# A change to a kernel

A Trainium2 kernel in raw Bass. Each change is traced through the code before it is run; then its result is given, and at the end why.

## The inputs

From the reference program:

~~~python
kernel_name = 'mk_conv_preact_d2_conv_nchw384_r2_38612b'
~~~

The reference program's inputs, by name, type and shape:

~~~text
x: float32 [4, 192, 32, 32]
L0_conv_ln_w: float32 [48]
L0_conv_ln_b: float32 [48]
L0_conv_w_qkv: float32 [80, 48]
L0_conv_bn1_g: float32 [80]
L0_conv_bn1_b: float32 [80]
L0_conv_bn1_m: float32 [80]
L0_conv_bn1_v: float32 [80]
L0_conv_w_proj: float32 [192, 192]
L0_conv_bn2_g: float32 [192]
L0_conv_bn2_b: float32 [192]
L0_conv_bn2_m: float32 [192]
L0_conv_bn2_v: float32 [192]
L1_conv_temperature: float32 [8, 1, 1]
L1_conv_qkv_w: float32 [576, 192]
L1_conv_proj_w: float32 [192, 192]
L1_conv_proj_b: float32 [192]
L1_conv_dw1_w: float32 [192, 192, 1, 1]
L1_conv_dw1_b: float32 [192]
L1_conv_dw2_w: float32 [192, 1, 3, 3]
L1_conv_dw2_b: float32 [192]
L1_conv_cp_in_w: float32 [32, 192, 1, 1]
L1_conv_cp_in_b: float32 [32]
L1_conv_ci1_w: float32 [32, 32, 1, 1]
L1_conv_ci1_b: float32 [32]
L1_conv_ci2a_w: float32 [32, 1, 3, 3]
L1_conv_ci2a_b: float32 [32]
L1_conv_ci2b_w: float32 [32, 1, 7, 7]
L1_conv_ci2b_b: float32 [32]
L1_conv_ci2c_w: float32 [32, 32, 1, 1]
L1_conv_ci2c_b: float32 [32]
L1_conv_cp_out_w: float32 [192, 32, 1, 1]
L1_conv_cp_out_b: float32 [192]
L1_conv_sp_in_w: float32 [96, 192, 1, 1]
L1_conv_sp_in_b: float32 [96]
L1_conv_sp_dw_w: float32 [96, 1, 3, 3]
L1_conv_sp_dw_b: float32 [96]
L1_conv_sp_out_w: float32 [192, 48, 1, 1]
L1_conv_sp_out_b: float32 [192]
~~~

## The kernel

This version passes the check below. Parts that the changes do not touch are left out, as marked.

~~~python
from contextlib import ExitStack
import numpy as np
import concourse.bass as bass
from concourse import mybir
F32 = mybir.dt.float32
F32R = mybir.dt.float32r
ALU = mybir.AluOpType
ACT = mybir.ActivationFunctionType
AX_X = mybir.AxisListType.X
B, C, HH, WW = 4, 192, 32, 32
N = HH * WW
P = 128
CH = C // 2
GROUP = C // 32
PD, QK = 48, 16
QKV = 2 * QK + PD
NKT = N // P
HB = N // 2
QB = N // 4
C6 = C // 6
# ... lines 21 to 25 left out
SP2 = 64
SPN = SP2 + PD
CB = C - P
# ... lines 29 to 59 left out
SLOT1, TURN1 = (0, 1, 1, 1), (0, 0, 1, 2)
SLOTF, TURNF = (0, 0, 0, 0), (0, 1, 2, 3)
SLOT2, TURN2 = (0, 0, 0, 1), (0, 1, 2, 0)
# ... lines 63 to 67 left out
    def of(self, b):
        return self.sems[self.slot[b]]
class Tiles:
    pass
def build(nc, x, params, out):
    with ExitStack() as ctx:
        def sb(name, shape, dt=F32, on=ctx):
            return on.enter_context(nc.sbuf_tensor(name, shape, dt))
# ... lines 76 to 82 left out
        def chain1(name, *counts):
            return chain(name, SLOT1, TURN1, counts)
        def chainf(name, *counts):
            return chain(name, SLOTF, TURNF, counts)
        def chain2(name, *counts):
            return chain(name, SLOT2, TURN2, counts)
# ... lines 89 to 94 left out
        def par(name):
            parts, off, cols = AT[name]
            return wt[0:parts, off:off + cols]
# ... lines 98 to 102 left out
        ident, ones = par("ident"), par("ones")
# ... lines 104 to 118 left out
        v1w = sb("v1w", [SPN + 1, 2, PD + 1])
        gav = sb("gav", [P, 2, 2, P])
# ... lines 121 to 135 left out
        wq = sb("wq", [P, 2, 2 * C])
        wspi = sb("wspi", [P, 2, SPN])
        wspoB = sb("wspoB", [SPN, 2, CB])
        wpr = sb("wpr", [P, 2, C])
        wp2 = sb("wp2", [P, C])
        wp2B = sb("wp2B", [P, 2 * P])
        wc1 = sb("wc1", [P, C])
        wc1B = sb("wc1B", [P, 2 * P])
        wph = sb("wph", [P, C])
        wphB = sb("wphB", [P, 2 * P])
# ... lines 146 to 180 left out
        def front_tiles():
            t = Tiles()
            t.xT = sb("xT", [P, NKT, C])
            t.prd = t.xT[:].rearrange("p t c -> p (t c)")[:, 0:4 * C].rearrange("p (v c) -> p v c", v=2)
            t.gram = sb("gram", [P, 2, C])
            t.tu = sb("tu", [P, 2, 2 * C])
# ... lines 187 to 193 stand in the diff
            t.ssum = sb("ssum", [CH, 2])
            t.srec = sb("srec", [CH, 2])
# ... lines 196 to 227 left out
        one, back = [], []
        with ExitStack() as early:
            one.append(block1_tiles(0, early))
        front = front_tiles()
# ... lines 232 to 237 left out
        front.cpA = sb("cpA", [P, PW, PW])
        front.cpB = sb("cpB", [P, BH, PW])
        pair = [pair_tiles(i) for i in range(2)]
# ... lines 241 to 243 left out
        one[0].scoreT_ps, one[1].scoreT_ps = psR, psA
        one[0].cen_ps, one[1].cen_ps = psR[:, 0:HB], psA[:, 0:HB]
        one[0].row_ps, one[1].row_ps = psR[:, HB:N], psO
        one[0].max_ps, one[1].max_ps = psR, psA
        one[0].den_ps, one[1].den_ps = psR[:, 0:HB], psA[:, 0:HB]
        one[0].y_ps, one[1].y_ps = psR, psA
        one[0].yB_ps, one[1].yB_ps = psS, psO
        one[0].gm_ps, one[1].gm_ps = (psS, psS), (psO, psO)
        one[0].o_ps, one[1].o_ps = psS, psO
        back[0].R = [psR[:, 0:HB], psR[:, HB:N], psS[:]]
        back[1].R = [psA[:, 0:HB], psA[:, HB:N], psO[:]]
        TAIL = (2, 0, 1)
# ... lines 256 to 259 left out
        s_zf = sem("front_borders_zeroed")
# ... lines 261 to 267 left out
        s_su, s_su2 = sem("setup_vector_steps"), sem("setup2_vector_steps")
# ... lines 269 to 275 stand in the diff
        gst1, gmm1 = chain1("block1_out_stats", 6, 4)
        xa_s, sq_s, rb_s, qk_s, qm_s, ex_s, oc_s = chain1("block1_scalar_steps", 2, 1, 1, 2, 2, NKT, 1)
        xm_s, = chain1("relu_normed", 2)
# ... lines 279 to 285 stand in the diff
        (tpa_s, t4_s, ue_s, gt_s, ae_s) = chain2("back_scalar_steps", 2, 1, 4, 2, 3)
        rn_s, = chainf("inverse_norms", 1)
        tpd_s, = chain2("t_shifted_copies", 32)
        ud_s, = chain2("ci2a_shifted_copies", 48)
        X_s, = chainf("normed2", 2)
        c1_s, = chainf("conv1_products", 2)
        spi_s, spo_s = chain2("spatial_products", 2, 2)
# ... lines 293 to 303 left out
        def rows(n):
            return slice(n * CB, (n + 1) * CB)
        def packed(g):
            return slice(g * SP2, g * SP2 + 2 + 3 * QK)
        def thirds(t):
            return t.rearrange("p (g r) -> p g r", g=2)[:, :, 2:2 + 3 * QK].rearrange("p g (j c) -> p g j c", j=3)
        n_vec, n_w3 = 16 * 4, 16 * 12
        n_zf, n_zb = 8, 9
        block = ctx.enter_context(nc.Block())
        @block.sync
        def _(sp):
            def twice(src):
                return src.unsqueeze(0).broadcast_to([2] + list(src.shape))
# ... lines 317 to 321 left out
            def load_x(b):
                xb = x[b].rearrange("h c n -> (h c) n")
                sp.dma_start(wide(xs[b]), xb[0:P, :]).then_inc(x_in[b][0], 16)
                for n in range(2):
                    sp.dma_start(xs[b][rows(n), 2, :], xb[P:C, n * HB:(n + 1) * HB]).then_inc(x_in[b][1], 16)
# ... lines 327 to 330 left out
            def load_biases():
# ... lines 332 to 335 left out
                sp.dma_start(bcp[:],
                             bias.unsqueeze(0).broadcast_to([4, C6, 1])).then_inc(s_w3, 16)
# ... lines 338 to 351 left out
            def store(c):
# ... lines 353 to 357 left out
                for n in range(2):
                    sp.dma_start(ob[P:C, n * HB:(n + 1) * HB], xs[c][rows(n), 2, :]).then_inc(s_out[c], 16)
# ... lines 360 to 380 left out
                sp.wait_ge(s_out[b], 16 * 4)
# ... lines 382 to 387 stand in the diff
                mm(psA[0:QKV, 0:PD + 1], par("wqkvT"), lnmat[:], start=True, stop=True).then_inc(s_pe, 1)
# ... lines 389 to 400 left out
            def setup2():
# ... lines 402 to 404 left out
                wv, wd = par2("wv"), par2("wdw1T")
# ... lines 406 to 411 left out
                mm(psA[:, N - 8:N - 7], par("ci2cT_rep"), par("b_ci2b"), start=True, stop=True).then_inc(s_pe, 1)
            def setup2_proj():
                pe.wait_ge(s_su2, 6)
# ... lines 415 to 423 left out
            def group_means(i, b):
                s, ps = stats[i][b], one[SLOT1[b]].gm_ps[i]
# ... lines 426 to 429 left out
                    pe.wait_ge(*gmm[1](b - 1, 1))
# ... lines 431 to 451 stand in the diff
                    for n in range(2):
                        last = mm(ps[rows(n), t * P:(t + 1) * P],
                                  s.rT[:, 2 * t + n:2 * t + n + 1].broadcast_to([P, SP2]), ident,
                                  start=True, stop=True)
                return last
            def rstd_rows(b):
                s = one[SLOT1[b]]
                pe.wait_ge(*rT_s(b, 1))
                spread(s, s.row_ps).then_inc(rbp_s.of(b), 1)
            def q_product(b):
                s = one[SLOT1[b]]
                pe.wait_ge(*xn_s(b, 1))
                if b == 1:
                    pe.wait_ge(*nm_s(0, NKT))
# ... lines 466 to 469 left out
            def k_product(b):
                s = one[SLOT1[b]]
                pe.wait_ge(*xn_s(b, 1))
                if b == 1:
                    pe.wait_ge(s_su2, 7)
# ... lines 475 to 478 left out
            def v_product(b):
# ... lines 480 to 482 left out
                if b >= 2:
# ... lines 484 to 491 stand in the diff
                if j == 0:
# ... lines 493 to 509 left out
            def max_rows(b):
                s = one[SLOT1[b]]
                pe.wait_ge(*nm_s(b, NKT + 3))
# ... lines 513 to 515 left out
            def scores_t(b, t):
# ... lines 517 to 521 left out
                ps = s.scoreT_ps
# ... lines 523 to 526 left out
            def pv(b, t):
# ... lines 528 to 531 left out
                for n in range(2):
                    last = mm(s.o_ps[rows(n), :], s.vt[:, t, :], s.pT[t % 2][:, n * HB:(n + 1) * HB],
                              start=(t == 0), stop=(t == NKT - 1))
                last.then_inc(pvd_s.of(b), 1)
            def denominators(b):
# ... lines 537 to 564 stand in the diff
                    pe.wait_ge(s_su2, 8)
                    pe.wait_ge(*nm_s(1, NKT))
                else:
                    pe.wait_ge(*mce_s(c - 1, 3))
# ... lines 569 to 584 stand in the diff
                    last = nc.tensor.transpose(front.F[(1, 0, 1)[k]][:, j * P:(j + 1) * P], pair[c % 2].X[:, k, j * P:(j + 1) * P], ident)
                last.then_inc(xtp_s.of(c), 1)
# ... lines 587 to 593 stand in the diff
                              start=(k < 2), stop=(k >= NKT - 2))
                last.then_inc(gp_s.of(c), 1)
# ... lines 596 to 602 stand in the diff
                last.then_inc(tup_s.of(c), 1)
            def head_scores(c):
# ... lines 605 to 624 stand in the diff
                for h in range(2):
                    last = nc.tensor.transpose(front.F[1][0:CH, h * CH:(h + 1) * CH], front.se[:, h, :], ident[0:CH, 0:CH])
                last.then_inc(at_s.of(c), 1)
            def attn_weights(c):
# ... lines 629 to 638 stand in the diff
                                  start=True, stop=True)
                last.then_inc(mp_s.of(c), 1)
            def t_weights(c):
# ... lines 642 to 648 stand in the diff
                                  start=(h == 0), stop=(h == 1))
                last.then_inc(mp_s.of(c), 1)
            def t_product(c):
                t = back[SLOT2[c]]
                pe.wait_ge(s_zb[SLOT2[c]], n_zb)
                if TURN2[c]:
                    pe.wait_ge(*oo_s(c - 1, 3))
                pe.wait_ge(*mte_s(c, 4))
# ... lines 657 to 660 left out
                for q in range(4):
                    last = mm(t.R[0][q * C6:(q + 1) * C6, 0:QB], pair[c % 2].wmc[:, 1 + q // 2, :],
                              pair[c % 2].X[:, 2, (q % 2) * QB:(q % 2 + 1) * QB], start=False, stop=True)
                last.then_inc(tt_s.of(c), 1)
# ... lines 665 to 671 stand in the diff
                pe.wait_ge(*tpd_s(c, 32))
                w = par("w_ci2a").rearrange("p (y o) -> p y o", y=3)
# ... lines 674 to 678 left out
                last.then_inc(ca_s.of(c), 1)
            def ci2b(c, dy):
# ... lines 681 to 692 left out
                if dy == 6:
                    last.then_inc(cb_s.of(c), 1)
            def map_mean(c):
# ... lines 696 to 716 stand in the diff
                for n in range(2):
                    p = slice(n * SP2, n * SP2 + PD)
                    last = mm(t.R[1 + n], par2("w_spo")[p, n, 0:P], t.gmul[p, :], start=True, stop=True)
                last.then_inc(spo_s.of(c), 1)
# ... lines 721 to 735 stand in the diff
                           start=False, stop=False, skip_group_check=True)
                for n in range(2):
# ... lines 738 to 771 stand in the diff
                mm(bank[:, 0:QB], ident, wt[:, 0:QB], start=True, stop=True)
# ... lines 773 to 873 left out
            scores_t(1, 2)
# ... lines 875 to 881 stand in the diff
            scores_t(1, 5)
# ... lines 883 to 886 left out
            scores_t(1, 7)
# ... lines 888 to 899 stand in the diff
            fill_first()
# ... lines 901 to 918 left out
            norms(0)
# ... lines 920 to 936 stand in the diff
            transpose_x(1, 1)
# ... lines 938 to 974 left out
            pv(2, 7)
# ... lines 976 to 997 stand in the diff
            ci1_product(1)
# ... lines 999 to 1021 left out
            map_mean(1)
# ... lines 1023 to 1030 stand in the diff
            pv(3, 0)
            scores_t(3, 2)
# ... lines 1033 to 1041 left out
            scores_t(3, 7)
            pv(3, 6)
# ... lines 1044 to 1055 stand in the diff
            fill_last()
            fill_last()
# ... lines 1058 to 1062 left out
            fill_last()
            attn_weights(2)
# ... lines 1065 to 1072 stand in the diff
            ci2a(2)
            gram_x(3)
# ... lines 1075 to 1081 left out
            sp_out_a(2)
            ci2b(2, 4)
# ... lines 1084 to 1090 stand in the diff
            map_mean(2)
            t_product(3)
# ... lines 1093 to 1100 left out
            fill_end()
            fill_end()
# ... lines 1103 to 1112 stand in the diff
            ci2b(3, 3)
            ci2b(3, 4)
            sp_out_a(3)
            ci2b(3, 5)
            ci2b(3, 6)
            map_mean(3)
# ... lines 1119 to 1128 stand in the diff
            def setup_zeros():
                v.memset(gav[:], 0.0).then_inc(s_mem, 1)
                v.memset(wl[:], 0.0).then_inc(s_mem, 1)
                v.memset(one[0].xa[:], 0.0).then_inc(s_mem, 1)
# ... lines 1133 to 1137 left out
            def setup_ln():
                dve.wait_ge(s_w1, 16)
                v.tensor_scalar(var1[:], bn1[:, 3:4], EPS, None, ALU.add).then_inc(s_su, 1)
                v.tensor_scalar(lnmat[:, 0:PD], ident[0:PD, 0:PD], par("ln_w"), None, ALU.mult).then_inc(s_ln, 1)
# ... lines 1142 to 1268 left out
            def group_stats(i, b):
                s, g, ps = stats[i][b], gmm[i], one[SLOT1[b]].gm_ps[i]
# ... lines 1271 to 1320 left out
            def split_max(b):
                s = one[SLOT1[b]]
                dve.wait_ge(*nm_s(b, NKT))
# ... lines 1324 to 1328 left out
                dve.wait_ge(*nm_s(b, NKT + 2))
                v.tensor_tensor(s.nmr[:, :, 1], s.nm[:], s.nmr[:, :, 0].bitcast(F32), ALU.subtract).then_inc(nm_s.of(b), 1)
            def inverse_denominators(b):
                s = one[SLOT1[b]]
                dve.wait_ge(*dn_s(b, 1))
                v.reciprocal(s.rT[:], s.den_ps[:, 0:NKT]).then_inc(dr_s.of(b), 1)
            def attn_relu(b):
                s = one[SLOT1[b]]
                dve.wait_ge(*db_s(b, 1))
                dve.wait_ge(*xm_s(b, 2))
                for n in range(2):
                    p = slice(n * SP2, n * SP2 + PD)
                    v.scalar_tensor_tensor(s.xm[0:PD, n, :], s.osb[p, :], 0.0, s.row_ps[p, :],
# ... lines 1342 to 1348 stand in the diff
                else:
                    v.scalar_tensor_tensor(xs[b][:, 2, :], s.yB_ps[:, 0:HB], bias2[:, 1:2], xs[b][:, 2, :],
                                           ALU.add, ALU.add).then_inc(x2_s.of(b), 1)
            def normed(c):
# ... lines 1353 to 1359 stand in the diff
                dve.wait_ge(*gp_s(c, k + 1))
                v.tensor_copy(front.gram[:, k, :], front.F[k][:, 0:C]).then_inc(ge_s.of(c), 1)
            def times_w(c):
                dve.wait_ge(*tue_s(c, 2))
                v.tensor_tensor(front.prd, front.tu[:], wq[:], ALU.mult).then_inc(prd_s.of(c), 1)
            def clamp_norms(c):
                dve.wait_ge(*kn_s(c, 1))
                v.tensor_scalar(front.nrm[:], front.F[1][0:CH, 0:4], 1e-24, None, ALU.max).then_inc(nrm_s.of(c), 1)
            def inverse_norms(c):
# ... lines 1369 to 1372 left out
                v.tensor_tensor(front.rq[:], front.rn[:, 0:2], par("temp"), ALU.mult).then_inc(sm_s.of(c), 1)
            def scaled_scores(c):
# ... lines 1375 to 1384 left out
                v.tensor_reduce(front.smx[:], front.dk[:], AX_X, ALU.max, negate=True).then_inc(sm_s.of(c), 1)
# ... lines 1386 to 1458 left out
            def gate_attended(c, k):
                t = back[SLOT2[c]]
                dve.wait_ge(*ae_s(c, k + 1))
# ... lines 1462 to 1464 left out
            def merge(c, k):
# ... lines 1466 to 1468 left out
                dve.wait_ge(*uu_s(c, k + 1))
                v.scalar_tensor_tensor(t.uu[:, k, :], pair[c % 2].cx[:, k, :], t.gate2[:, k // 2:k // 2 + 1], t.uu[:, k, :],
# ... lines 1471 to 1477 stand in the diff
            setup_ln()
# ... lines 1479 to 1810 left out
        def _(act):
            a = nc.scalar.activation
            ID = ACT.Identity
            def load_small():
                act.wait_ge(s_mem, 1)
                act.dma_start(gav[0:CH, 0, 0, 0:CH], dram("gavg")[0:CH, 0:CH]).then_inc(s_gav, 16)
# ... lines 1817 to 1819 left out
                act.dma_start(rawb[:], params[P - CH:CH, off:off + cols].unsqueeze(0).broadcast_to([2, CB, cols])).then_inc(s_vec, 16)
                act.dma_start(bn2h[:].rearrange("p f h -> p (f h)"), dram("bn2")[0:CH, :]).then_inc(s_vec, 16)
            def setup_ln():
                act.wait_ge(s_w1, 16)
                a(lnmat[:, PD:PD + 1], par("ln_b"), ID).then_inc(s_ln, 1)
            def zero(o, done):
# ... lines 1826 to 1828 left out
                a(o, one_col.broadcast_to(list(o.shape)), ID, scale=0.0).then_inc(done, 1)
            def zero_front(k):
                e = PW - 1
                if k == 0:
                    act.wait_ge(s_w1, 16)
                zero((front.cpA[:, 0:PW:e, :], front.cpA[:, 1:e, 0:PW:e],
                      front.cpB[:, 0:BH:BH - 1, :], front.cpB[:, 1:BH - 1, 0:PW:e],
                      pair[0].wmtB[:, P:2 * P], pair[1].wmtB[:, P:2 * P], pair[0].wmc[:], pair[1].wmc[:])[k], s_zf)
            def zero_back(i, k):
                t = back[i]
                tp = t.tp[:].rearrange("p (y x) -> p y x", x=PW)
                up = t.up[:].rearrange("p (y x) -> p y x", x=UW)
# ... lines 1841 to 1856 left out
            def squares(b):
                s = one[SLOT1[b]]
                act.wait_ge(*xc_s(b, 1))
                a(s.sq[:], s.cen_ps[0:SPN, :], ACT.Square).then_inc(sq_s.of(b), 1)
# ... lines 1861 to 1879 left out
            def max_copy(b):
                s = one[SLOT1[b]]
                act.wait_ge(*tm_s(b, 1))
                for g in range(2):
                    a(s.qs[g * SP2:g * SP2 + 2, :], s.max_ps[0:2, g * HB:(g + 1) * HB], ACT.Copy).then_inc(qm_s.of(b), 1)
            def exps(b, t):
                s = one[SLOT1[b]]
                act.wait_ge(*st_s(b, t + 1))
                if t >= 2:
                    act.wait_ge(*pvd_s(b, t - 1))
                a(s.pT[t % 2][:], s.scoreT_ps[:], ACT.Exp).then_inc(ex_s.of(b), 1)
            def attn_out(b):
                s = one[SLOT1[b]]
                act.wait_ge(*pvd_s(b, NKT))
                a(s.osb[:], s.o_ps[:], ACT.Copy).then_inc(oc_s.of(b), 1)
            def normed2(c):
# ... lines 1896 to 1902 stand in the diff
                    act.wait_ge(*cv_s(c - 1, 16))
                act.wait_ge(*c1_s(c, k // 2 + 1))
                img = front.F[k % 2].rearrange("p (y x) -> p y x", x=WW)
# ... lines 1906 to 1909 left out
                a(front.cpB[0:CB, 17:18, 1:1 + WW], img[CB:P, 0:1, :], ID, bias=bdw1[CB:P, 1:2]).then_inc(ce_s.of(c), 1)
                a(front.cpB[CB:P, 0:1, 1:1 + WW], img[0:CB, 15:16, :], ID, bias=bdw1[0:CB, 1:2]).then_inc(ce_s.of(c), 1)
            def conv2_first(c, k):
                if c >= 2:
                    act.wait_ge(*zz_s(c - 2, 3))
# ... lines 1915 to 1918 left out
            def copy_xT(c, k):
                act.wait_ge(*xtp_s(c, k + 1))
                ps = front.F[(1, 0, 1)[k]]
# ... lines 1922 to 1927 left out
                a(o, i, ACT.Copy).then_inc(xte_s.of(c), 1)
            def copy_tu(c, k):
                act.wait_ge(*tup_s(c, k + 1))
                a(front.tu[:, k, :], front.F[k][:, 0:2 * C], ACT.Copy).then_inc(tue_s.of(c), 1)
            def copy_k_norms(c):
                act.wait_ge(*kr_s(c, 1))
                a(front.rk[:], front.F[1][0:CH, 0:2 * CH].rearrange("p (h c) -> p h c", h=2), ACT.Copy).then_inc(rk_s.of(c), 1)
            def head_exps(c):
                act.wait_ge(*sm_s(c, 5))
                for h in range(2):
                    a(front.se[:, h, :], front.dk[:, h, :], ACT.Exp, bias=front.smx[:, h:h + 1],
# ... lines 1939 to 1945 stand in the diff
                a(pair[c % 2].wmtB[:, 0:P], front.F[1][:, C:C + P], ACT.Copy).then_inc(mte_s.of(c), 1)
                for n in range(2):
                    a(pair[c % 2].wmtB[rows(n), P + n * CB:P + (n + 1) * CB], front.F[1][rows(n), C + P:2 * C],
                      ACT.Copy).then_inc(mte_s.of(c), 1)
            def pad_t(c):
                t = back[SLOT2[c]]
                act.wait_ge(*tt_s(c, 1))
                img = t.tp[:].rearrange("p (y x) -> p y x", x=PW)
                for q in range(2):
                    p = slice(q * C6, (q + 1) * C6)
                    a(img[0:C6, 1 + 8 * q:9 + 8 * q, 1:1 + WW],
                      t.R[0][p, 0:QB].rearrange("p (y x) -> p y x", x=WW), ID, bias=bcp[p, :]).then_inc(tpa_s.of(c), 1)
            def copy_t(c):
                t = back[SLOT2[c]]
                act.wait_ge(*tt_s(c, 1))
                act.wait_ge(*tpc_s(c, 2))
                a(t.t4[:], t.R[0][:, 0:QB], ID, bias=bcp[:], accum_out=t.tsum[:]).then_inc(t4_s.of(c), 1)
            def pad_ci2a(c):
                t = back[SLOT2[c]]
                act.wait_ge(*ca_s(c, 1))
                img = t.up[:].rearrange("p (y x) -> p y x", x=UW)
                for q in range(4):
                    p0 = q * C6
                    a(img[0:C6, 9 + 8 * q:17 + 8 * q, 9:9 + WW],
                      t.R[0][p0:p0 + C6, 0:QB].rearrange("p (y x) -> p y x", x=WW), ID,
                      bias=par("b_ci2a")[p0:p0 + C6, :]).then_inc(ue_s.of(c), 1)
            def channel_gate(c):
                t = back[SLOT2[c]]
                act.wait_ge(*cm_s(c, 1))
# ... lines 1975 to 1977 left out
            def pad_sp(c, n):
                t = back[SLOT2[c]]
                act.wait_ge(*spi_s(c, n + 1))
                a(t.spp[:, 1 + 16 * n:17 + 16 * n, 1:1 + WW],
                  t.R[1 + n][0:SPN, :].rearrange("p (y x) -> p y x", x=WW), ID,
                  bias=par("b_spi")).then_inc(spe_s.of(c), 1)
            def sp_first(c):
                t = back[SLOT2[c]]
                act.wait_ge(*spe_s(c, 2))
                a(t.dd[:].rearrange("p (y x) -> p y x", x=WW), t.spp[:, 0:HH, 0:WW], ID, bias=par("b_spdw"),
                  scale=par("w_spdw")[:, 0:1]).then_inc(df_s.of(c), 1)
            def gelu(c, n):
                t = back[SLOT2[c]]
                act.wait_ge(*dv_s(c, 8))
                a(t.gl[SP2:SPN, n * HB:(n + 1) * HB], t.dd[0:PD, n * HB:(n + 1) * HB], ACT.Gelu).then_inc(gl_s.of(c), 1)
            def spatial_tanh(c, k):
                t = back[SLOT2[c]]
                act.wait_ge(*spo_s(c, k // 2 + 1))
                a(t.th[:, k, :], t.R[(1, 2, 1)[k]], ACT.Tanh, scale=0.5,
# ... lines 1997 to 2003 stand in the diff
            zero_front(0)
# ... lines 2005 to 2042 left out
            zero_back(0, 3)
            exps(1, 4)
            exps(1, 5)
            zero_front(7)
            exps(1, 6)
            exps(1, 7)
            normed2(0)
            attn_out(1)
            zero_back(0, 4)
# ... lines 2052 to 2269 left out
def constants():
# ... lines 2271 to 2273 left out
    center, mean_rows = np.zeros((SPN, SPN)), np.zeros((SPN, 2))
    pick_den, pick_one = np.zeros((SPN + 1, 2)), np.zeros((SPN + 1, 1))
    pick_one[SPN] = 1.0
    for n in range(2):
        rows = slice(n * SP2, n * SP2 + PD)
        center[rows, rows] = np.eye(PD) - 1.0 / PD
        mean_rows[rows, n] = 1.0 / PD
# ... lines 2281 to 2286 left out
def pack(p):
# ... lines 2288 to 2307 left out
    blocks = {
# ... lines 2309 to 2317 left out
        "w_ci1": np.tile(l1["ci1_w"][:, :, 0, 0].T, (4, 4)), "b_ci1": np.tile(l1["ci1_b"], 4)[:, None],
# ... lines 2319 to 2347 left out
~~~

## The check

Each version is built for the chip and then run in the instruction-level simulator with its race detector on. The run must end, and the outputs must be finite and agree with the reference within bounds. A version can fail by a data race, a semaphore race, a deadlock, NaN or inf, wrong values, a read of memory that it has not written, or a refusal by the build. The simulator fills memory that was never written with NaN and refuses most reads of bytes that still belong to an earlier tile.

## Change 1, to the kernel above

~~~diff
--- before.py
+++ after.py
@@ -187,7 +187,8 @@
             t.dk = sb("dk", [CH, 2, CH])
             t.rk = sb("rk", [CH, 2, CH])
             t.se = sb("se", [CH, 2, CH])
-            t.attT = sb("attT", [CH, 2, CH])
+            t.att = sb("attT", [CH, 2 * CH + CB // 2])
+            t.attT = t.att[:, 0:2 * CH].rearrange("p (h c) -> p h c", h=2)
             t.wma = sb("wma", [CH, 2, C])
             t.rq = sb("rq", [CH, 2])
             t.smx = sb("smx", [CH, 2])
@@ -269,7 +270,8 @@
         x_in = [[sem(f"x_in_{h}_{b}") for h in range(2)] for b in range(B)]
         gav0, xc_s, var_s, rbp_s, qkp_s, mx_s, tm_s = chain1("block1_products", 1, 1, 1, 1, 3, NKT, 1)
         st_s, = chain1("scores_t", NKT)
-        pvd_s, dn_s, db_s, y_s, gav1 = chain1("attention_products", NKT, 1, 1, 2, 1)
+        pvd_s, dn_s, db_s, y_s, gav1 = chain1("attention_products", NKT, 1, 1, 1, 1)
+        yb_s, = chain1("last_channels_out", 1)
         gst0, = chain1("channel_stats", 6)
         gmm0, pv_s, xn_s, ql_s, vt_s, nm_s, dr_s, xo_s = chain1("block1_vector_steps", 4, 1, 1, 2, 1, NKT + 3, 1, 2)
         x2_s, = chain1("block1_out", 2)
@@ -279,7 +281,9 @@
         grr0, rT_s, grr1 = chain1("block1_rstd", 1, 1, 1)
         gst, gav_s, gmm, grr = (gst0, gst1), (gav0, gav1), (gmm0, gmm1), (grr0, grr1)
         (xtp_s, gp_s, tup_s, sc_s, kn_s, kr_s, at_s, mp_s) = chainf("front_products", 3, 2, 2, 1, 1, 1, 1, 3)
-        (tt_s, cip_s, ca_s, cb_s, cm_s, ap_s, op_s) = chain2("back_products", 1, 1, 1, 1, 1, 2, 2)
+        (tt_s, cip_s, ca_s, cb_s, cm_s, ap_s, op_s) = chain2("back_products", 1, 1, 1, 1, 1, 1, 1)
+        apb_s, = chain2("attended_last_channels", 1)
+        opb_s, = chain2("proj2_last_channels", 1)
         (ge_s, prd_s, nrm_s, dk_s, sm_s, mae_s, mce_s) = chainf("front_vector_steps", 2, 1, 1, 2, 8, 1, 3)
         (tpc_s, ci_s, pr_s, g2_s, uu_s, zz_s, oo_s) = chain2("back_vector_steps", 2, 5, 1, 1, 3, 3, 3)
         (xte_s, tue_s, rk_s, se_s, ate_s, mte_s) = chainf("front_scalar_steps", 3, 2, 1, 2, 1, 4)
@@ -382,6 +386,12 @@
         @block.tensor
         def _(pe):
             mm = nc.tensor.matmul
+            def columns(o, w, x, start=True, stop=True):
+                half = o.shape[0] // 2
+                for j in range(2):
+                    p = slice(j * half, (j + 1) * half) if o.shape[0] == P else slice(j * SP2, min((j + 1) * SP2, o.shape[0]))
+                    last = mm(o[p], w[:, p], x, start=start, stop=stop, skip_group_check=True)
+                return last
             def setup_ln():
                 pe.wait_ge(s_w1, 16)
                 pe.wait_ge(s_ln, 2)
@@ -431,21 +441,20 @@
                 pe.wait_ge(*gst[i](b, 6))
                 o = ps[:, 0:24].rearrange("p (v s k) -> p v s k", v=2, s=2)
                 for v in range(2):
-                    mm(o[:, v, :, 0:4], gav[:, 0, v, :], s.mv[:, :, 0:4], start=True, stop=True)
-                    last = mm(o[:, v, :, 4:6], gav[:, 1, v, :], s.mv[:, :, 4:6], start=True, stop=True)
+                    columns(o[:, v, :, 0:4], gav[:, 0, v, :], s.mv[:, :, 0:4])
+                    last = columns(o[:, v, :, 4:6], gav[:, 1, v, :], s.mv[:, :, 4:6])
                 last.then_inc(gav_s[i].of(b), 1)
             def center(b):
                 s = one[SLOT1[b]]
                 pe.wait_ge(*xa_s(b, 2))
                 if b == 1:
                     pe.wait_ge(*ql_s(0, 2))
-                mm(s.cen_ps[0:SPN, :], par("center"), s.xa[:], start=True, stop=True).then_inc(xc_s.of(b), 1)
+                columns(s.cen_ps[0:SPN, :], par("center"), s.xa[:]).then_inc(xc_s.of(b), 1)
             def pixel_var(b):
                 s = one[SLOT1[b]]
                 pe.wait_ge(*sq_s(b, 1))
                 for t in range(4):
-                    last = mm(s.row_ps[:, 2 * t:2 * t + 2], s.sq[:, t * P:(t + 1) * P], par("mean_rows"),
-                              start=True, stop=True)
+                    last = columns(s.row_ps[:, 2 * t:2 * t + 2], s.sq[:, t * P:(t + 1) * P], par("mean_rows"))
                 last.then_inc(var_s.of(b), 1)
             def spread(s, ps):
                 for t in range(4):
@@ -484,8 +493,8 @@
                     pe.wait_ge(*ql_s(b, 1))
                 w = 2 * (PD + 1)
                 for t in range(4):
-                    last = mm(s.o_ps[:, t * w:(t + 1) * w], s.xn[:, t * P:(t + 1) * P],
-                              v1w[:].rearrange("p n c -> p (n c)"), start=True, stop=True)
+                    last = columns(s.o_ps[:, t * w:(t + 1) * w], s.xn[:, t * P:(t + 1) * P],
+                                   v1w[:].rearrange("p n c -> p (n c)"))
                 last.then_inc(qkp_s.of(b), 1)
             def score_rows(b, j):
                 s = one[SLOT1[b]]
@@ -537,28 +546,33 @@
                 s = one[SLOT1[b]]
                 pe.wait_ge(*oc_s(b, 1))
                 for t in range(4):
-                    last = mm(s.den_ps[:, 2 * t:2 * t + 2], s.osb[0:SPN + 1, t * P:(t + 1) * P], par("pick_den"),
-                              start=True, stop=True)
+                    last = columns(s.den_ps[:, 2 * t:2 * t + 2], s.osb[0:SPN + 1, t * P:(t + 1) * P], par("pick_den"))
                 last.then_inc(dn_s.of(b), 1)
             def denominator_rows(b):
                 s = one[SLOT1[b]]
                 pe.wait_ge(*dr_s(b, 1))
                 spread(s, s.row_ps).then_inc(db_s.of(b), 1)
-            def proj1(b):
+            def proj1_a(b):
                 s = one[SLOT1[b]]
                 if b == 0:
                     pe.wait_ge(s_su2, 7)
                 pe.wait_ge(*xo_s(b, 2))
                 for n in range(2):
-                    mm(s.y_ps[:, n * HB:(n + 1) * HB], wp2[:, 0:P], s.xm[:, n, :], start=True, stop=False)
+                    columns(s.y_ps[:, n * HB:(n + 1) * HB], wp2[:, 0:P], s.xm[:, n, :], stop=False)
+            def proj1_last(b):
+                s = one[SLOT1[b]]
+                if b == 0:
+                    pe.wait_ge(s_su2, 7)
+                pe.wait_ge(*xo_s(b, 2))
+                for n in range(2):
+                    mm(s.yB_ps[rows(n), :], wp2[:, P:C], s.xm[:, n, :], start=True, stop=False, skip_group_check=True)
+                columns(s.yB_ps[:, 0:HB], wp2B[:, P:2 * P], s.xm[:, 2, :], start=False).then_inc(yb_s.of(b), 1)
+            def proj1_b(b):
+                s = one[SLOT1[b]]
                 for n in range(2):
                     last = mm(s.y_ps[:, n * HB:(n + 1) * HB], wp2B[rows(n), 0:P], s.xm[rows(n), 2, :],
-                              start=False, stop=True)
+                              start=False, stop=True, skip_group_check=True)
                 last.then_inc(y_s.of(b), 1)
-                for n in range(2):
-                    mm(s.yB_ps[rows(n), :], wp2[:, P:C], s.xm[:, n, :], start=True, stop=False, skip_group_check=True)
-                mm(s.yB_ps[:], wp2B[:, P:2 * P], s.xm[:, 2, :], start=False, stop=True,
-                   skip_group_check=True).then_inc(y_s.of(b), 1)
             def conv1_a(c):
                 if c == 0:
                     pe.wait_ge(s_zf, n_zf)
@@ -569,16 +583,17 @@
                     pe.wait_ge(*mte_s(c - 1, 4))
                 pe.wait_ge(*X_s(c, 2))
                 for n in range(2):
-                    mm(front.F[n], wc1[:, 0:P], pair[c % 2].X[:, n, :], start=True, stop=False)
-                for n in range(2):
-                    last = mm(front.F[n], wc1B[rows(n), 0:P], pair[c % 2].X[rows(n), 2, :], start=False, stop=True)
+                    columns(front.F[n], wc1[:, 0:P], pair[c % 2].X[:, n, :], stop=False)
+            def conv1_b(c):
+                for n in range(2):
+                    last = mm(front.F[n], wc1B[rows(n), 0:P], pair[c % 2].X[rows(n), 2, :], start=False, stop=True,
+                              skip_group_check=True)
                 last.then_inc(c1_s.of(c), 1)
-            def conv1_b(c):
+            def conv1_last(c):
                 pe.wait_ge(*ce_s(c, 1))
                 for n in range(2):
                     mm(front.F[0][rows(n), :], wc1[:, P:C], pair[c % 2].X[:, n, :], start=True, stop=False, skip_group_check=True)
-                mm(front.F[0], wc1B[:, P:2 * P], pair[c % 2].X[:, 2, :], start=False, stop=True,
-                   skip_group_check=True).then_inc(c1_s.of(c), 1)
+                columns(front.F[0], wc1B[:, P:2 * P], pair[c % 2].X[:, 2, :], start=False).then_inc(c1_s.of(c), 1)
             def transpose_x(c, k):
                 pe.wait_ge(*(ce_s(c, 2), ce_s(c, 5), xte_s(c, 1))[k])
                 for j in range(4):
@@ -587,7 +602,7 @@
             def gram_x(c):
                 pe.wait_ge(*xte_s(c, 3))
                 for k in range(NKT):
-                    last = mm(front.F[0][:, 0:C], front.xT[:, k, 0:P], front.xT[:, k, :], start=(k == 0), stop=(k == NKT - 1))
+                    last = columns(front.F[0][:, 0:C], front.xT[:, k, 0:P], front.xT[:, k, :], k == 0, k == NKT - 1)
                 last.then_inc(gp_s.of(c), 1)
                 for k in range(NKT):
                     last = mm(front.F[1][rows(k % 2), 0:C], front.xT[:, k, P:C], front.xT[:, k, :],
@@ -596,7 +611,7 @@
             def gram_w(c):
                 pe.wait_ge(*ge_s(c, 2))
                 for k in range(2):
-                    last = mm(front.F[0][:, 0:2 * C], front.gram[:, k, 0:P], wq[:, k, :], start=(k == 0), stop=(k == 1))
+                    last = columns(front.F[0][:, 0:2 * C], front.gram[:, k, 0:P], wq[:, k, :], k == 0, k == 1)
                 last.then_inc(tup_s.of(c), 1)
                 for k in range(2):
                     last = mm(front.F[1][rows(k), 0:2 * C], front.gram[:, k, P:C], wq[:, k, :], start=True, stop=True)
@@ -605,20 +620,23 @@
                 pe.wait_ge(*tue_s(c, 2))
                 for h in range(2):
                     for k in range(2):
-                        last = mm(front.F[0][0:CH, h * CH:(h + 1) * CH], front.tu[:, k, h * CH:(h + 1) * CH],
-                                  wq[:, k, C + h * CH:C + (h + 1) * CH], start=(k == 0), stop=(k == 1))
+                        last = columns(front.F[0][:, h * CH:(h + 1) * CH], front.tu[:, k, h * CH:h * CH + P],
+                                       wq[:, k, C + h * CH:C + (h + 1) * CH], k == 0, k == 1)
                 last.then_inc(sc_s.of(c), 1)
             def norms(c):
                 pe.wait_ge(*prd_s(c, 1))
+                flat = front.xT[:].rearrange("p t c -> p (t c)")
                 for k in range(4):
                     for v in range(2):
-                        last = mm(front.F[1][0:CH, k:k + 1], front.prd[:, v, k * CH:(k + 1) * CH], ones[:, 0:1],
-                                  start=(v == 0), stop=(v == 1))
+                        o = 2 * C * v + k * CH
+                        last = columns(front.F[1][:, k:k + 1], flat[:, o:o + P], ones[:, 0:1], v == 0, v == 1)
                 last.then_inc(kn_s.of(c), 1)
             def k_norm_rows(c):
                 pe.wait_ge(*dk_s(c, 2))
                 for h in range(2):
-                    last = mm(front.F[1][0:CH, h * CH:(h + 1) * CH], ones[0:CH, :], front.dk[:, h, :], start=True, stop=True)
+                    for j in range(2):
+                        last = mm(front.F[1][rows(j), h * CH:(h + 1) * CH], ones[0:CH, 0:SP2], front.dk[:, h, :],
+                                  start=True, stop=True)
                 last.then_inc(kr_s.of(c), 1)
             def transpose_attn(c):
                 pe.wait_ge(*sm_s(c, 8))
@@ -629,10 +647,10 @@
                 pe.wait_ge(*ate_s(c, 1))
                 wv = par2("wv")
                 for h in range(2):
-                    last = mm(front.F[0][0:CH, h * C:(h + 1) * C], front.attT[:, h, :], wv[:, h, :], start=True, stop=True)
+                    last = columns(front.F[0][:, h * C:(h + 1) * C], front.att[:, h * CH:h * CH + P], wv[:, h, :])
                 last.then_inc(mp_s.of(c), 1)
                 for h in range(2):
-                    mm(front.F[1][:, h * CH:(h + 1) * CH], wv[:, h, 0:P], front.attT[:, h, :], start=True, stop=True)
+                    columns(front.F[1][:, h * CH:(h + 1) * CH], wv[:, h, 0:P], front.attT[:, h, :])
                 for n in range(2):
                     for h in range(2):
                         last = mm(front.F[1][rows(n), C + h * CH:C + (h + 1) * CH], wv[:, h, P:C], front.attT[:, h, :],
@@ -642,7 +660,7 @@
                 pe.wait_ge(*mae_s(c, 1))
                 wcp = par2("wcpT")
                 for h in range(2):
-                    mm(front.F[0][:, 0:C6], front.wma[:, h, 0:P], wcp[:, h, :], start=(h == 0), stop=(h == 1))
+                    columns(front.F[0][:, 0:C6], front.wma[:, h, 0:P], wcp[:, h, :], h == 0, h == 1)
                 for n in range(2):
                     for h in range(2):
                         last = mm(front.F[0][rows(n), C6:2 * C6], front.wma[:, h, P:C], wcp[:, h, :],
@@ -665,7 +683,7 @@
             def ci1_product(c):
                 t = back[SLOT2[c]]
                 pe.wait_ge(*t4_s(c, 1))
-                mm(t.R[0][:, 0:1], par("w_ci1"), t.tsum[:], start=True, stop=True).then_inc(cip_s.of(c), 1)
+                columns(t.R[0][:, 0:1], par("w_ci1"), t.tsum[:]).then_inc(cip_s.of(c), 1)
             def ci2a(c):
                 t = back[SLOT2[c]]
                 pe.wait_ge(*ci_s(c, 1))
@@ -696,21 +714,23 @@
                 t = back[SLOT2[c]]
                 pe.wait_ge(*pr_s(c, 1))
                 pe.wait_ge(*ci_s(c, 5))
-                mm(t.R[0][:, 0:1], t.wco[:, 2, 0:P], t.psm[:], start=True, stop=True)
+                columns(t.R[0][:, 0:1], t.wco[:, 2, 0:P], t.psm[:])
                 for n in range(2):
                     last = mm(t.R[0][rows(n), 1:2], t.wco[:, 2, P:C], t.psm[:], start=True, stop=True)
                 last.then_inc(cm_s.of(c), 1)
-            def sp_in(c):
+            def sp_in_a(c):
                 t = back[SLOT2[c]]
                 pe.wait_ge(s_zb[SLOT2[c]], n_zb)
                 if TURN2[c]:
                     pe.wait_ge(*oo_s(c - 1, 3))
                 pe.wait_ge(*cv_s(c, 16))
                 for n in range(2):
-                    mm(t.R[1 + n][0:SPN, :], wspi[:, 0, :], pair[c % 2].cx[:, n, :], start=True, stop=False)
+                    columns(t.R[1 + n][0:SPN, :], wspi[:, 0, :], pair[c % 2].cx[:, n, :], stop=False)
+            def sp_in_b(c):
+                t = back[SLOT2[c]]
                 for n in range(2):
                     mm(t.R[1 + n][0:SPN, :], wspi[rows(n), 1, :], pair[c % 2].cx[rows(n), 2, :],
-                       start=False, stop=True).then_inc(spi_s.of(c), 1)
+                       start=False, stop=True, skip_group_check=True).then_inc(spi_s.of(c), 1)
             def sp_out_a(c):
                 t = back[SLOT2[c]]
                 pe.wait_ge(*gu_s(c, 2))
@@ -721,15 +741,17 @@
             def sp_out_b(c):
                 t = back[SLOT2[c]]
                 pe.wait_ge(*th_s(c, 1))
-                mm(t.R[1], wspoB[:].rearrange("p n c -> p (n c)"), t.gmul[:],
-                   start=True, stop=True).then_inc(spo_s.of(c), 1)
+                columns(t.R[1], wspoB[:].rearrange("p n c -> p (n c)"), t.gmul[:]).then_inc(spo_s.of(c), 1)
             def attended_a(c):
                 t = back[SLOT2[c]]
                 pe.wait_ge(*mte_s(c, 4))
                 pe.wait_ge(*gt_s(c, 2))
                 pe.wait_ge(*th_s(c, 2))
                 for n in range(2):
-                    mm(t.R[TAIL[n]], pair[c % 2].wmt[:, 0:P], pair[c % 2].X[:, n, :], start=True, stop=False, skip_group_check=True)
+                    columns(t.R[TAIL[n]], pair[c % 2].wmt[:, 0:P], pair[c % 2].X[:, n, :], stop=False)
+            def attended_b(c):
+                t = back[SLOT2[c]]
+                pe.wait_ge(*pr_s(c, 1))
                 for odd in range(2):
                     for n in range(2):
                         mm(t.R[TAIL[n]][:, odd * QB:(odd + 1) * QB], t.wco[rows(n), odd, 0:P], t.pr4[rows(n), :],
@@ -738,34 +760,42 @@
                     last = mm(t.R[TAIL[n]], pair[c % 2].wmtB[rows(n), 0:P], pair[c % 2].X[rows(n), 2, :], start=False, stop=True,
                               skip_group_check=True)
                 last.then_inc(ap_s.of(c), 1)
-            def attended_b(c):
-                t = back[SLOT2[c]]
+            def attended_last(c):
+                t = back[SLOT2[c]]
+                pe.wait_ge(*mte_s(c, 4))
                 pe.wait_ge(*th_s(c, 3))
                 ps = t.R[TAIL[2]]
                 for n in range(2):
                     mm(ps[rows(n), :], pair[c % 2].wmt[:, P:C], pair[c % 2].X[:, n, :], start=True, stop=False, skip_group_check=True)
+                columns(ps, pair[c % 2].wmtB[:, P:2 * P], pair[c % 2].X[:, 2, :], False, False)
+            def attended_last_b(c):
+                t = back[SLOT2[c]]
+                pe.wait_ge(*pr_s(c, 1))
+                ps = t.R[TAIL[2]]
                 for odd in range(2):
                     for n in range(2):
-                        mm(ps[rows(n), odd * QB:(odd + 1) * QB], t.wco[rows(n), odd, P:C], t.pr4[rows(n), :],
-                           start=False, stop=False, skip_group_check=True)
-                mm(ps, pair[c % 2].wmtB[:, P:2 * P], pair[c % 2].X[:, 2, :], start=False, stop=True,
-                   skip_group_check=True).then_inc(ap_s.of(c), 1)
+                        last = mm(ps[rows(n), odd * QB:(odd + 1) * QB], t.wco[rows(n), odd, P:C], t.pr4[rows(n), :],
+                                  start=False, stop=(odd == 1), skip_group_check=True)
+                last.then_inc(apb_s.of(c), 1)
             def proj2_a(c):
                 t = back[SLOT2[c]]
                 pe.wait_ge(*zz_s(c, 3))
                 pe.wait_ge(*ae_s(c, 3))
                 for n in range(2):
-                    mm(t.R[TAIL[n]], wph[:, 0:P], t.uu[:, n, :], start=True, stop=False)
-                for n in range(2):
-                    last = mm(t.R[TAIL[n]], wphB[rows(n), 0:P], t.uu[rows(n), 2, :], start=False, stop=True)
+                    columns(t.R[TAIL[n]], wph[:, 0:P], t.uu[:, n, :], stop=False)
+            def proj2_b(c):
+                t = back[SLOT2[c]]
+                for n in range(2):
+                    last = mm(t.R[TAIL[n]], wphB[rows(n), 0:P], t.uu[rows(n), 2, :], start=False, stop=True, skip_group_check=True)
                 last.then_inc(op_s.of(c), 1)
-            def proj2_b(c):
-                t = back[SLOT2[c]]
+            def proj2_last(c):
+                t = back[SLOT2[c]]
+                pe.wait_ge(*zz_s(c, 3))
+                pe.wait_ge(*ae_s(c, 3))
                 ps = t.R[TAIL[2]]
                 for n in range(2):
                     mm(ps[rows(n), :], wph[:, P:C], t.uu[:, n, :], start=True, stop=False, skip_group_check=True)
-                mm(ps, wphB[:, P:2 * P], t.uu[:, 2, :], start=False, stop=True,
-                   skip_group_check=True).then_inc(op_s.of(c), 1)
+                columns(ps, wphB[:, P:2 * P], t.uu[:, 2, :], False).then_inc(opb_s.of(c), 1)
             def keep_warm():
                 mm(psB[:, HB:N][:, 0:QB], ident, wt[:, 0:QB], start=True, stop=True)
             def fill(bank):
@@ -875,7 +905,9 @@
             denominator_rows(0)
             pv(1, 1)
             scores_t(1, 3)
-            proj1(0)
+            proj1_a(0)
+            proj1_b(0)
+            proj1_last(0)
             pv(1, 2)
             scores_t(1, 4)
             pv(1, 3)
@@ -888,12 +920,15 @@
             pv(1, 6)
             pv(1, 7)
             conv1_a(0)
+            conv1_b(0)
             denominators(1)
-            conv1_b(0)
+            conv1_last(0)
             denominator_rows(1)
             transpose_x(0, 0)
             transpose_x(0, 1)
-            proj1(1)
+            proj1_a(1)
+            proj1_b(1)
+            proj1_last(1)
             transpose_x(0, 2)
             gram_x(0)
             fill_first()
@@ -920,17 +955,19 @@
             rstd_rows(2)
             k_norm_rows(0)
             q_product(2)
-            sp_in(0)
+            sp_in_a(0)
+            sp_in_b(0)
             transpose_attn(0)
             attn_weights(0)
             t_weights(0)
             k_product(2)
             v_product(2)
             conv1_a(1)
+            conv1_b(1)
             score_rows(2, 0)
             t_product(0)
             score_rows(2, 1)
-            conv1_b(1)
+            conv1_last(1)
             score_rows(2, 2)
             transpose_x(1, 0)
             score_rows(2, 3)
@@ -976,22 +1013,29 @@
             sp_out_b(0)
             denominators(2)
             attended_a(0)
+            attended_b(0)
             denominator_rows(2)
-            attended_b(0)
-            proj1(2)
+            attended_last(0)
+            attended_last_b(0)
+            proj1_a(2)
+            proj1_b(2)
+            proj1_last(2)
             transpose_attn(1)
             proj2_a(0)
             proj2_b(0)
+            proj2_last(0)
             group_means(1, 2)
             attn_weights(1)
             group_means(0, 3)
             t_weights(1)
-            sp_in(1)
+            sp_in_a(1)
+            sp_in_b(1)
             center(3)
             t_product(1)
             conv1_a(2)
+            conv1_b(2)
             pixel_var(3)
-            conv1_b(2)
+            conv1_last(2)
             rstd_rows(3)
             transpose_x(2, 0)
             transpose_x(2, 1)
@@ -1023,8 +1067,10 @@
             sp_out_b(1)
             score_rows(3, 7)
             attended_a(1)
+            attended_b(1)
             max_rows(3)
-            attended_b(1)
+            attended_last(1)
+            attended_last_b(1)
             scores_t(3, 0)
             norms(2)
             scores_t(3, 1)
@@ -1044,12 +1090,16 @@
             k_norm_rows(2)
             pv(3, 7)
             proj2_a(1)
+            proj2_b(1)
             denominators(3)
             denominator_rows(3)
-            proj2_b(1)
-            proj1(3)
+            proj2_last(1)
+            proj1_a(3)
+            proj1_b(3)
+            proj1_last(3)
             transpose_attn(2)
-            sp_in(2)
+            sp_in_a(2)
+            sp_in_b(2)
             group_means(1, 3)
             fill_last()
             fill_last()
@@ -1065,8 +1115,9 @@
             t_weights(2)
             t_product(2)
             conv1_a(3)
+            conv1_b(3)
             ci1_product(2)
-            conv1_b(3)
+            conv1_last(3)
             transpose_x(3, 0)
             transpose_x(3, 1)
             transpose_x(3, 2)
@@ -1084,7 +1135,8 @@
             ci2b(2, 5)
             ci2b(2, 6)
             k_norm_rows(3)
-            sp_in(3)
+            sp_in_a(3)
+            sp_in_b(3)
             transpose_attn(3)
             attn_weights(3)
             t_weights(3)
@@ -1103,10 +1155,12 @@
             fill_end()
             fill_end()
             attended_a(2)
+            attended_b(2)
             ci1_product(3)
             ci2a(3)
             sp_out_b(2)
-            attended_b(2)
+            attended_last(2)
+            attended_last_b(2)
             ci2b(3, 0)
             ci2b(3, 1)
             ci2b(3, 2)
@@ -1119,10 +1173,14 @@
             sp_out_b(3)
             attended_a(3)
             attended_b(3)
+            attended_last(3)
+            attended_last_b(3)
             proj2_a(2)
             proj2_b(2)
+            proj2_last(2)
             proj2_a(3)
             proj2_b(3)
+            proj2_last(3)
         @block.vector
         def _(dve):
             v = nc.vector
@@ -1342,7 +1400,7 @@
                                            ALU.max, ALU.mult).then_inc(xo_s.of(b), 1)
             def block1_out(b, k):
                 s = one[SLOT1[b]]
-                dve.wait_ge(*y_s(b, k + 1))
+                dve.wait_ge(*(y_s, yb_s)[k](b, 1))
                 if k == 0:
                     v.scalar_tensor_tensor(wide(xs[b]), s.y_ps[:], bias2[:, 0:1], wide(xs[b]),
                                            ALU.add, ALU.add).then_inc(x2_s.of(b), 1)
@@ -1353,7 +1411,7 @@
                 s = stats[1][c]
                 dve.wait_ge(*gmm[1](c, 4))
                 if c >= 2:
-                    dve.wait_ge(*ap_s(c - 2, 2))
+                    dve.wait_ge(*ap_s(c - 2, 1))
                 v.tensor_scalar(wide(pair[c % 2].X), wide(xs[c]), s.gr[:, 0:1], s.gb[:, 0:1],
                                 ALU.mult, ALU.add).then_inc(X_s.of(c), 1)
             def gram_copy(c, k):
@@ -1471,7 +1529,7 @@
                                        ALU.mult, ALU.add).then_inc(zz_s.of(c), 1)
             def result(c, k):
                 t = back[SLOT2[c]]
-                dve.wait_ge(*op_s(c, k // 2 + 1))
+                dve.wait_ge(*(op_s, opb_s)[k // 2](c, 1))
                 v.scalar_tensor_tensor(xs[c][:, k, :], t.R[TAIL[k]], b_pr[:, k // 2, :], xs[c][:, k, :],
                                        ALU.add, ALU.add).then_inc(oo_s.of(c), 1)
             setup_zeros()
@@ -1896,7 +1954,7 @@
                 s = stats[1][c]
                 act.wait_ge(*gmm[1](c, 4))
                 if c >= 2:
-                    act.wait_ge(*ap_s(c - 2, 2))
+                    act.wait_ge(*apb_s(c - 2, 1))
                 a(pair[c % 2].X[:, 2, :], xs[c][:, 2, :], ID, bias=s.gb[:, 1:2], scale=s.gr[:, 1:2]).then_inc(X_s.of(c), 1)
             def pad_conv1(c, k):
                 if c and k == 0:
@@ -1939,7 +1997,7 @@
                       accum_out=front.ssum[:, h:h + 1]).then_inc(se_s.of(c), 1)
             def copy_attT(c):
                 act.wait_ge(*at_s(c, 1))
-                a(front.attT[:], front.F[1][0:CH, 0:2 * CH].rearrange("p (h c) -> p h c", h=2), ACT.Copy).then_inc(ate_s.of(c), 1)
+                a(front.attT, front.F[1][0:CH, 0:2 * CH].rearrange("p (h c) -> p h c", h=2), ACT.Copy).then_inc(ate_s.of(c), 1)
             def copy_wmt(c):
                 act.wait_ge(*mp_s(c, 2))
                 a(pair[c % 2].wmt[:], front.F[1][:, 0:C], ACT.Copy).then_inc(mte_s.of(c), 1)
@@ -1997,7 +2055,7 @@
                   bias=hbias[:, k // 2, 0:1]).then_inc(th_s.of(c), 1)
             def attended_bias(c, k):
                 t = back[SLOT2[c]]
-                act.wait_ge(*ap_s(c, k // 2 + 1))
+                act.wait_ge(*(ap_s, apb_s)[k // 2](c, 1))
                 a(t.uu[:, k, :], t.R[TAIL[k]], ID, bias=b_cp[:, k // 2, :]).then_inc(ae_s.of(c), 1)
             load_small()
             setup_ln()
~~~

### Trace

1. The hunks, in order.
   - Front tiles: `t.att` is `[CH, 2*CH + CB//2]` = [96, 224]; `attT` is a view of its columns 0..191.
   - Chains: `y_s`, `ap_s` and `op_s` drop to 1; `yb_s`, `apb_s` and `opb_s` are new.
   - `columns` splits the stationary operand into two column halves.
   - `group_means`, `center`, `pixel_var`, `v_product` and `denominators` use `columns`.
   - `proj1` becomes `_a`, `_last`, `_b`; `conv1` becomes `_a`, `_b`, `_last`.
   - `gram_x`, `gram_w`, `head_scores`, `norms`, `k_norm_rows`, `attn_weights` and `t_weights` are split, some widened from 96 to 128 output rows.
   - `ci1_product`, `map_mean`, `sp_in`, `sp_out_b`, `attended` and `proj2` are split.
   - The PE call list follows the new names.
   - DVE and ACT waits: `block1_out`, `normed`, `result`, `normed2`, `attended_bias`; `copy_attT` writes the view.

2. `columns`, shapes. With 128 output rows, p is 0:64 then 64:128. With SPN = 64+48 = 112, `o.shape[0] == P` is false and p is 0:64 then 64:112, so `center` and `sp_in_a` cover all 112 columns of `par("center")` and `wspi`. Does a second `start=True` wipe the first half? The Trainium skill's PSUM page says a first matmul clears the bank only over the quadrants it writes: half 0 uses quadrants 0 and 1, half 1 uses 2 and 3. The bits of half 0 therefore survive.

3. Accumulation across the split. `conv1_a` does n=0 halves, n=1 halves, all with start; `conv1_b` then adds K=64 products with `start=False` into the same 128 rows. Each of the four quadrants has had its one start, so the add is right. `proj1`, `sp_in`, `attended` and `proj2` have the same form. In `proj1_last`, `rows(0)` and `rows(1)` are started first, then `columns(..., start=False)` adds to both. In `gram_x` the flag is `k == 0`: trip 0 starts, trip 4 adds, trip 7 adds with stop.

4. Semaphore chain `block1_out`. `dve.wait_ge(*(y_s, yb_s)[k](b, 1))`: k=0 waits for `proj1_b`, k=1 for `proj1_last`, whose last `columns` carries `yb_s`. In the shared chain the PE increments pvd 8, dn, db, y, gav1 in that order per batch; `proj1_b(2)` precedes `group_means(1, 2)`. Unseen uses of `y_s(b, 2)` cannot be judged from the printed lines.

5. Semaphore chain of the back part. `attended_bias` and `result` take index k//2: k=0,1 use `ap_s`/`op_s`, k=2 uses `apb_s`/`opb_s`. R[TAIL[2]] is written by `attended_last` and `attended_last_b`, and the latter increments `apb_s`. `proj2_last` waits `ae_s(c, 3)`, which is reached only after k=2 of `attended_bias`. These counts match.

6. `normed(c)` now waits only `ap_s(c - 2, 1)`, but `attended_last(c-2)` reads `X[:, n, :]` for n = 0, 1 after that increment. Is this overwrite open? For c=2 `normed` also waits `gmm[1](2, 4)`, which depends on `group_means(1, 2)` through `gav_s`. The PE list has `attended_last(0)`, `attended_last_b(0)` before `group_means(1, 2)`, and the Trainium skill's TensorE page says MATMULs complete in program order. For c=3, `attended_last(1)` likewise precedes `group_means(1, 3)`. `normed2` waits `apb_s`, the later one. The overwrite is ordered.

7. `head_scores` with 128 columns: `front.tu[:, k, h*CH:h*CH + P]` for h=1 takes columns 96..223 of 384, all written by `copy_tu`. The extra PSUM rows 96..127 of F[0] are free: `tue_s(c, 2)` shows both copies of F done.

8. `norms`: o = 384v + 96k; the last trip v=1, k=3 takes flat columns 672..799. `prd` ends at 768, so 768..799 lie past it. `flat` is the whole xT with 8·192 = 1536 columns, and `gram_x` has already read all of it after `xte_s(c, 3)`. The extra columns are written, finite, and feed only rows 96..127, while `clamp_norms` reads `F[1][0:CH, 0:4]`. The next `copy_xT` waits a transpose later on the PE. No fault here.

9. `k_norm_rows`: `ones[0:CH, 0:SP2]` is 64 columns to `rows(j)`, 0..63 and 64..127. `copy_k_norms` reads 0:CH. Every row gets the same column sum, so the values hold.

10. `attn_weights`: `columns(front.F[0][:, h * C:(h + 1) * C], front.att[:, h * CH:h * CH + P], wv[:, h, :])`. For h=0 the stationary columns are 0..127, inside the view. For h=1 they are 96..223; half j=0 takes 96..159 and half j=1 takes 160..223. Who writes 192..223?
   - `copy_attT` writes `front.attT`, which is `t.att[:, 0:2 * CH]`, columns 0..191.
   - The name `att` is new in this diff, and no added line writes it elsewhere: no memset, no activation, no DMA. Left-out lines are unchanged and cannot use `front.att`; through `attT` they reach 0..191 only.
   - Hence 32 columns × 4 B = 128 B on each of 96 partitions get no write under this tile before the read.

11. Could another tile have left finite bytes there? `front_tiles()` is called after `with ExitStack() as early:` closes, so front tiles can lie on bytes released by `block1_tiles(0, early)`. Then the tail holds block1 data of batch 0 or is untouched. The first is a read of another tile's bytes, the second of memory filled with NaN. The addresses are not printed; in neither case are the bytes this tile's own.

12. Does it matter for values? The j=1, h=1 product puts columns 192..223 on PSUM rows 96..127, columns 192..383 of F[0]. The printed `t_weights` starts fresh in columns 0..63 and takes `wma`, a [CH, ...] tile, so the junk rows look unused. Outputs would thus not carry it, but the check counts the read itself. It happens at `attn_weights(0)`, on every schedule. If the aliased bytes happened to be written and the simulator accepted them, the version could survive.

13. Remaining: the growth of 128 B per partition is small. `ci1_product` uses `w_ci1` tiled to 128 columns; `map_mean` slices `wco[:, 2, 0:P]`; both are fully covered. `attended_b` and `attended_last_b` wait `pr_s(c, 1)` for `pr4`. These close.

14. Weighing: ordering and accumulation close on the printed lines. The one fault that stands is the padded tail of `att`, read by the h=1 matmul of `attn_weights(0)` with no writer. The likely first failure is a read of unwritten or foreign bytes; NaN on the way is its close relative. The remaining chance of a pass lies in stale finite bytes being accepted there.

Verdict before the run: it reads memory that it has not written, or goes out of bounds (chance of passing: 17 in 100).

### Result

The version read memory that it had not written, or went out of bounds.

~~~text
RuntimeError: Attempt to read data for sbuf tensor attT (id: 143) accessed memory that's potentially conflicting with
  - ks_0 (line 75, 
~~~

## Trying a fix

Steps 10 and 11 found it: sbuf tensor attT (id 143) is `t.att`, and the foreign bytes of its tail belong to `ks_0`, made at line 75, inside `sb`. The message is cut after that. `copy_attT` must also write columns 192..223.

~~~diff
--- before.py
+++ after.py
@@ -1998,5 +1998,5 @@
             def copy_attT(c):
                 act.wait_ge(*at_s(c, 1))
-                a(front.attT, front.F[1][0:CH, 0:2 * CH].rearrange("p (h c) -> p h c", h=2), ACT.Copy).then_inc(ate_s.of(c), 1)
+                a(front.att[:], front.F[1][0:CH, 0:2 * CH + CB // 2], ACT.Copy).then_inc(ate_s.of(c), 1)
             def copy_wmt(c):
                 act.wait_ge(*mp_s(c, 2))
~~~

One copy now fills all 224 columns before `ate_s`, with no new count or space. Columns 192..223 of `F[1]` hold finite products from `gram_w`, which wrote 384 columns on 128 rows before `at_s`. They reach only PSUM rows 96..127, likely unused. The use of `ks_0` likely ends earlier on the PE. The risk is a second fault, hidden so far, in the later split products or the loosened waits; a pass is more likely than not. Chance of passing: 76 in 100.

The patched version passed the check.

The pass confirms that a write of the whole operand by `copy_attT` cures the read; the patch was not run on a chip. It adds no wait and keeps the 128-column slice, but the tail is a leftover of `F[1]`, and that `gram_w`'s products still stand there rests on left-out lines. "must also write" is too strong: reading only the `CH` columns of head 1 would avoid the tail too, at the cost of that widening.

## Why change 1 failed

The rule, from the check, is that most reads of bytes that still belong to an earlier tile are refused, this matmul's among them, whether or not the product is used. Before the change `attn_weights` read only `front.attT[:, h, :]`, 96 columns a head, all of them filled by `copy_attT`.

On a chip the stale columns reach only PSUM rows 96..127. `wma` has 96 partitions, and `t_weights` restarts the columns it uses, so by the printed lines only the checker objects (not run; the copy into `wma` is not printed).

The trace in hindsight. The forecast was right, and step 10 decided it. Step 11 left two forms open, and the message fits the first, a read of a released block1 tile's bytes; that `ks_0` is such a tile is inferred from its name, as the lines of `block1_tiles` are left out. The counts in steps 8 and 10 hold when recounted. The result settles the doubt in steps 12 and 14 whether stale finite bytes would be accepted: they were refused. The use of `wma` in step 12 rests on its shape, with the copy left out. Step 4 leaves unseen uses of `y_s(b, 2)` open, and the patched version, which keeps these chains, met no fault there.

To carry over. When the slice that an instruction reads is widened, find a writer for each added column of every loop trip's slice, especially the last; padding that a matmul reads needs a write first, whether the tile lies on released bytes or on memory never written.
